# A change to a kernel

A Trainium2 kernel in Tile. Each change is traced through the code before it is run; then its result is given, and at the end why.

## The inputs

The reference program's inputs, by name, type and shape:

~~~text
x: float32 [4096, 64]
adj: float32 [4096, 4096]
L0_gnn_weight: float32 [64, 64]
L0_gnn_bias: float32 [64]
L1_gnn_W: float32 [64, 64]
L1_gnn_b: float32 [64]
L1_gnn_scale: float32 []
L1_gnn_Wq: float32 [64, 64]
L1_gnn_bq: float32 [64]
L1_gnn_scale_q: float32 []
L1_gnn_Wk: float32 [64, 64]
L1_gnn_bk: float32 [64]
L1_gnn_scale_k: float32 []
L1_gnn_att_bias: float32 []
L1_gnn_att_scale: float32 []
L2_gnn_W1: float32 [64, 64]
L2_gnn_wih1: float32 [192, 64]
L2_gnn_whh1: float32 [192, 64]
L2_gnn_bih1: float32 [192]
L2_gnn_bhh1: float32 [192]
L2_gnn_W2: float32 [64, 64]
L2_gnn_wih2: float32 [192, 64]
L2_gnn_whh2: float32 [192, 64]
L2_gnn_bih2: float32 [192]
L2_gnn_bhh2: float32 [192]
L3_gnn_W: float32 [64, 64]
~~~

## The kernel

This version passes the check below. Parts that the changes do not touch are left out, as marked.

~~~python
import math
from contextlib import ExitStack
import concourse.bass as bass
import concourse.tile as tile
from concourse import mybir
from concourse.masks import make_identity
from concourse._compat import with_exitstack
F32 = mybir.dt.float32
BF16 = mybir.dt.bfloat16
I32 = mybir.dt.int32
AF = mybir.ActivationFunctionType
ALU = mybir.AluOpType
AX = mybir.AxisListType
I16 = mybir.dt.int16
F8 = mybir.dt.float8e4
P = 128
D = 64
NH = 2
CW = 512
# ... lines 20 to 30 left out
def general_kernel(ctx: ExitStack, tc: tile.TileContext, t: dict, out: bass.AP):
    nc = tc.nc
    adjT = t["adjT"]
    N = adjT.shape[0]
    NB = N // P
# ... lines 36 to 38 left out
    const = ctx.enter_context(tc.tile_pool(name="const", bufs=1))
    keep = ctx.enter_context(tc.tile_pool(name="keep", bufs=1))
    adjp = ctx.enter_context(tc.tile_pool(name="adj", bufs=2))
# ... lines 42 to 45 left out
    accp = ctx.enter_context(tc.tile_pool(name="acc", bufs=1, space=bass.MemoryType.PSUM))
# ... lines 47 to 49 left out
    def load(name, shape, src):
        w = const.tile(shape, F32, name=name)
        nc.scalar.dma_start(w, src)
        return w
    def load_aug(name, w_src, b_src):
        w = const.tile([D + 1, w_src.shape[1]], F32, name=name)
        nc.scalar.dma_start(w[:D, :], w_src)
        nc.scalar.dma_start(w[D:D + 1, :], b_src)
        return w
    def load_scalar(name):
        s = t[name]
# ... lines 61 to 67 stand in the diff
        X.append(xh)
    ident = const.tile([P, P], F32, name="ident")
    make_identity(nc, ident)
    w0 = load("w0", [D, D], t["L0_w"])
    b0 = load("b0", [D, 1], t["L0_b"])
    w1 = load_aug("w1", t["L1_WT"], t["L1_b"])
# ... lines 74 to 80 left out
    w3 = load("w3", [D, D], t["L3_w"])
# ... lines 82 to 88 left out
    att_mul = const.tile([P, 1], F32, name="att_mul")
    nc.vector.reciprocal(att_mul, att_scale)
    nc.vector.tensor_scalar(att_mul, att_mul, 2.0, None, op0=ALU.mult)
    att_add = const.tile([P, 1], F32, name="att_add")
# ... lines 93 to 96 left out
    after = const.tile([P, P], F32, name="after")
    nc.vector.tensor_scalar(after, diff, 0.0, None, op0=ALU.is_gt)
# ... lines 99 to 106 left out
    def stat(name="st"):
        return small.tile([P, HB], F32, tag="st", name=name)
    def rows(s, w=D):
        return bcast(s[:, :, None], [P, HB, w])
    def sumsq(v, w=D):
        sq = nm_tile("sq")
# ... lines 113 to 124 left out
    def relu_ln(xh, dst):
        m = stat("mean")
        nc.vector.tensor_reduce(m, xh, AX.X, ALU.add)
        nc.vector.tensor_scalar(m, m, 1.0 / D, None, op0=ALU.mult)
        xc = nm_tile("xc")
        nc.vector.tensor_tensor(xc, xh, rows(m), ALU.subtract)
        v = sumsq(xc)
        nc.vector.tensor_scalar(v, v, 1.0 / D, LN_EPS, op0=ALU.mult, op1=ALU.add)
        nc.scalar.activation(v, v, AF.Sqrt)
        nc.vector.scalar_tensor_tensor(dst, xc, 0.0, rows(recip(v)), op0=ALU.max, op1=ALU.mult)
# ... lines 135 to 148 left out
    def fm_tile(name="fm", **kw):
        return feat.tile([D + 1, HN], F32, tag=kw.pop("tag", "fm"), name=name, **kw)
    def linear(fm, w, k):
        ps = wkp.tile([P, HB, D], F32, tag="wk", name="ps_l")
# ... lines 153 to 155 left out
    def to_nm(src, rows_in, slot, use):
        per = 1024 // slot
        for g in range(HB // per):
            ps = wkp.tile([P, per, slot], F32, tag="wk", name="ps_n")
            for j in range(per):
                b = g * per + j
                nc.tensor.transpose(ps[:, j, :rows_in], src[:rows_in, b * P:(b + 1) * P],
                                    ident[:rows_in, :rows_in])
            use(g * per, per, ps)
# ... lines 165 to 199 left out
    def evac_copy(m):
        def evac(h, accs):
            agg[h] = feat.tile([D + 2, HN], F32, tag="agg", name="agg", bufs=2)
            if m == D:
                nc.vector.memset(agg[h][D:D + 1, :], 1.0)
            for c in range(NCH):
                cols = slice(c * CW, (c + 1) * CW)
                if c % 2:
                    nc.vector.tensor_copy(agg[h][:m, cols], accs[c])
                else:
                    nc.scalar.activation(agg[h][:m, cols], accs[c], AF.Copy)
        return evac
    S = {}
    def s_tile(layer, h, w=D):
        s = keep.tile([P, HB, D + 2], F32, tag="S", name=f"S{layer}_{h}", bufs=4)
        S[layer, h] = s[:, :, :w]
# ... lines 216 to 218 left out
    def pre0(h):
        hn = nm_tile("h0")
        relu_ln(X[h], hn)
        fm = fm_tile("h0T")
        to_fm(hn, fm)
        nc.vector.tensor_copy(s_tile(0, h), linear(fm, w0, D))
    later = {}
    def weigh0(h, i, pair, s, a):
# ... lines 227 to 230 left out
        for j in (1, 0):
            first = i == 0 and j == 1
# ... lines 233 to 256 left out
        def add(g, n, ps):
            nc.vector.tensor_tensor(X[h][:, g:g + n, :], X[h][:, g:g + n, :], ps, ALU.add)
# ... lines 259 to 261 left out
    def lorentz(fm, w, es, dst, negate_time):
# ... lines 263 to 266 left out
        nc.vector.tensor_scalar(tm, tm, es, 1.1, op0=ALU.mult, op1=ALU.add)
        sq = sumsq(hs[:, :, 1:], D - 1)
# ... lines 269 to 276 left out
    def pre1(h):
        hn = nm_tile("h1")
        relu_ln(X[h], hn)
        fm = fm_tile("h1T")
# ... lines 281 to 314 left out
    def post1(h):
# ... lines 316 to 319 left out
        sq = nm_tile("sq1")
# ... lines 321 to 330 left out
    def source2(h, step, g, gT):
        G[step, h], GT[step, h] = g, gT
        to_fm(g, gT)
        nc.vector.tensor_copy(s_tile(2 + step, h), linear(gT, ggc_w[step][0], D))
# ... lines 335 to 338 left out
    def gates(h, step, dst):
        _, wih, whh = ggc_w[step]
# ... lines 341 to 362 left out
        g = nm_tile("g1", tag="g1", bufs=2)
# ... lines 364 to 375 left out
    def artanh(x):
        xc = stat("xc")
        nc.vector.tensor_scalar(xc, x, ARTANH_BOUND, None, op0=ALU.min)
# ... lines 379 to 381 left out
        nc.vector.scalar_tensor_tensor(q, xc, 1.0, q, op0=ALU.add, op1=ALU.mult)
# ... lines 383 to 390 left out
        nc.vector.scalar_tensor_tensor(p, p, 1.0, xc, op0=ALU.add, op1=ALU.mult)
        low = small.tile([P, HB], I32, tag="low", name="low", bufs=2)
        nc.vector.tensor_scalar(low, xc, 0.25, None, op0=ALU.is_lt)
# ... lines 394 to 402 left out
    def pre3(h):
        hn = nm_tile("h3")
        relu_ln(X[h], hn)
        fm = fm_tile("h3T")
# ... lines 407 to 418 left out
        g = recip(g)
        nc.vector.tensor_scalar(g, g, 2.0, None, op0=ALU.mult)
        s = s_tile(4, h, D + 2)
# ... lines 422 to 428 stand in the diff
        def take(g, n, ps):
            nc.scalar.activation(v[:, g:g + n, :], ps[:, :, :D], AF.Copy)
            nc.vector.tensor_copy(den[:, g:g + n], ps[:, :, D])
            nc.vector.tensor_copy(alpha[:, g:g + n], ps[:, :, D + 1])
        to_nm(agg[h], D + 2, P, take)
        sgn = stat("sgn")
# ... lines 435 to 462 left out
NQ = 4
QB = 8
CB = 4
ST = 6 * CB
W0 = float(2.0 ** 27)
ARTANH_POLY = (0.12665942141368103, 0.14198115009486945, 0.20001985304354072, 0.3333331767428446, 1.0000000001971052)
class Layout:
# ... lines 470 to 478 stand in the diff
    def __init__(self, e, dur, ins, outs, run, kinds=()):
        self.e, self.dur, self.ins, self.outs, self.run, self.kinds = e, dur, ins, outs, run, kinds
def names(*aps):
    return [a.tensor.name for a in aps if isinstance(a, bass.AP)]
class Weave:
    LAG = dict(P=0.4, D=0.08, A=0.08, G=0.1, S=3.0)
    def __init__(self):
        self.t = dict.fromkeys("PDAGS", 0.0)
        self.at, self.used = {}, {}
        self.banks = {1: [0.0] * 4, 2: [0.0] * 2}
        self.kind = {}
        self.work, self.back, self.width = [], [], 2
        self.late = 0.0
        self.quiet = False
        self.dma = 0.0
# ... lines 494 to 496 left out
    def ready(self, e, ins, outs=(), kinds=()):
# ... lines 498 to 502 left out
        for k in set(kinds):
            free = sorted(self.banks[k])
# ... lines 505 to 513 left out
    def take(self, kind, make):
        free = self.banks[kind]
# ... lines 516 to 518 left out
        ps = make()
        self.kind[ps.tensor.name] = kind
        return ps
    def free(self, ps):
        k = ps.tensor.name
        self.banks[self.kind.pop(k)].append(self.used[k][0])
    def land(self, k, dur):
        self.dma = max(self.dma, self.t["P"]) + dur
        self.at[k] = self.dma + 2.4, "S"
    def add(self, gen, back=False):
        piece = [gen, None]
        (self.back if back else self.work).append(piece)
        self.step(piece, None)
    def step(self, piece, result):
# ... lines 533 to 556 left out
    def wait(self, ins, outs):
        until = self.ready("P", ins, outs)
# ... lines 559 to 578 left out
    def force(self, back=False):
# ... lines 580 to 582 left out
    def until(self, key, done):
        while key not in done:
            self.force()
    def finish(self):
        while self.work:
            self.force()
TABLES = {AF.Sigmoid: 0, AF.Tanh: 0, AF.Ln: 1, AF.Exp: 2}
class Engine:
    def __init__(self, weave, e, real, later):
# ... lines 592 to 598 stand in the diff
    def __getattr__(self, name):
        fn, w = getattr(self.real, name), self.weave
        def call(*args, **kw):
            outs = names(args[0], kw.get("accum_out"))
            ins = names(*args[1:], *(v for k, v in kw.items() if k != "accum_out"))
            n = max(math.prod(a.shape[1:]) for a in args if isinstance(a, bass.AP))
# ... lines 605 to 607 left out
            def run():
                more = 0.0
                if name == "activation" and args[2] in TABLES:
                    more = 1.3 if w.table != TABLES[args[2]] else 0.0
                    w.table = TABLES[args[2]]
                w.book(self.e, dur + more, ins, outs)
                if name == "dma_start":
                    for k in outs:
                        w.land(k, 1.4 if "whole" in k else 0.8)
                return fn(*args, **kw)
# ... lines 618 to 624 left out
def fast_kernel(ctx: ExitStack, tc: tile.TileContext, t: dict, out: bass.AP, flag: bass.AP):
    nc = tc.nc
    adjT = t["adjT"]
    N = adjT.shape[0]
    NB = N // P
    L = Layout()
    const = ctx.enter_context(tc.tile_pool(name="fconst", bufs=1))
    b1p = ctx.enter_context(tc.tile_pool(name="fb1", bufs=8))
    b2p = ctx.enter_context(tc.tile_pool(name="fb2", bufs=20))
    b4p = ctx.enter_context(tc.tile_pool(name="fb4", bufs=6))
# ... lines 635 to 637 left out
    weave = Weave()
    free = weave.free
    def one(name):
        return weave.take(1, lambda: psp.tile([P, CW], F32, tag="one", name=name, bufs=4))
    def two(name):
        return weave.take(2, lambda: psp.tile([P, 2 * CW], F32, tag="two", name=name, bufs=2))
    def bank(kind, name):
        return one(name) if kind == 1 else two(name)[:, :CW]
    def b2(name, shape=(P, QB, D), dtype=F32):
        return b2p.tile(list(shape), dtype, tag="b2", name=name)
    def stat(name, n):
        return small.tile([P, ST], F32, tag="st", name=name)[:, :n]
    V, S_, G_, Y_ = (Engine(weave, e, real, False) for e, real in
# ... lines 651 to 666 stand in the diff
    ident = const.tile([P, P], F32, name="fident")
    make_identity(nc, ident)
    diff = b2("diff", (P, P))
    nc.gpsimd.iota(diff, pattern=[[-1, P]], base=0, channel_multiplier=1, allow_small_or_imprecise_dtypes=True)
    after = b2("after", (P, P))
    V.tensor_scalar(after, diff, 0.0, None, op0=ALU.is_gt)
    tri = const.tile([P, P], BF16, name="ftri")
    V.scalar_tensor_tensor(tri, ident, -MAX_NEIGH, after, op0=ALU.mult, op1=ALU.add)
# ... lines 675 to 696 stand in the diff
        r = stat("rc", v.shape[1])
        yield DV.reciprocal(r, v)
        return r
    def rsqrt(v):
        n = v.shape[1]
# ... lines 702 to 704 left out
        a, u, z = stat("nt", n), stat("nu", n), stat("ny", n)
# ... lines 706 to 708 left out
        yield DV.scalar_tensor_tensor(y, a, 5.0, y, op0=ALU.add, op1=ALU.mult)
        yield DV.tensor_tensor(a, y, y, ALU.mult)
# ... lines 711 to 722 stand in the diff
    def book_pe(o, lhsT, rhs, passes):
        k, m, n = lhsT.shape[0], math.prod(lhsT.shape[1:]), math.prod(rhs.shape[1:])
# ... lines 725 to 728 left out
        weave.book("P", dur + ((0.18 if passes == 4 else 0.115) if tiled != weave.tiled else 0.0), names(lhsT, rhs), names(o))
        weave.tiled = tiled
    def mm(o, lhsT, rhs, start=True, stop=True):
        weave.wait(names(lhsT, rhs), names(o))
        book_pe(o, lhsT, rhs, 4 if lhsT.dtype == F32 else 1)
        nc.tensor.matmul(o, lhsT, rhs, start=start, stop=stop, skip_group_check=True)
# ... lines 735 to 737 left out
    def PE(ins, run, dur, kinds=()):
        return Op("P", dur, names(*ins), (), run, kinds)
    def like(o, rhs):
        return o if len(rhs.shape) == 2 else o.rearrange("p (j n) -> p j n", n=rhs.shape[2])
    def transpose4(src, kind, dst):
        def run():
            ps = bank(kind, "ps_t")
            for j in range(4):
                turn4(ps[:, j * P:(j + 1) * P], src[:, 2 * j:2 * j + 2, :].rearrange("p t d -> p (t d)"))
            return ps
        ps = yield PE([src], run, 0.6, [kind])
        yield AC.activation(dst, ps, AF.Copy)
        free(ps)
    def linear4(fm, weights, kind):
        def run():
            ps = bank(kind, "ps_l")
            for j in range(4):
                mm(ps[:, j * P:(j + 1) * P], fm[:, j * P:(j + 1) * P], weights)
            return ps
# ... lines 757 to 795 stand in the diff
        def run():
            ps = bank(kind, "ps_n")
            for j in range(4):
                turn4(ps[:, j * P:(j + 1) * P], a[:, j * P:(j + 1) * P])
            return ps
        ps = yield PE([a], run, 0.7, [kind])
        return blocks(ps)
# ... lines 803 to 833 stand in the diff
            if j == 15:
                r = stat("odd", 1)
                yield DV.tensor_reduce(r, odd, AX.X, ALU.add)
                yield DV.tensor_tensor(odds, odds, r, ALU.add)
        def run():
            ps = two("flag_ps")
            mm(ps[:1, :1], odds, ones)
            return ps
# ... lines 842 to 870 stand in the diff
                return
            q, b, w0, w1 = waiting[0]
            if b == NB - 1:
                acc[q] = [one(f"acc{c}") for c in (0, 1)]
            for c in (0, 1):
                add_hm(acc[q], 0, b, c, w0[c], b == NB - 1)
            add_hm(acc[q], 0, b - 1, 0, w1[0], False)
            yield
            add_hm(acc[q], 0, b - 1, 1, w1[1], False)
            for i, wt in enumerate((w0, w1)):
                for c in (0, 1):
                    add_lo(acc[q], 0, b - i, c, wt[c], b - i == 0)
            waiting.pop(0)
# ... lines 884 to 896 stand in the diff
                w0 = turn(q, b)
                weave.draw()
                next(first, None)
                weave.draw()
                w1 = turn(q, b - 1)
                weave.draw()
# ... lines 903 to 916 stand in the diff
            for x in cnt:
                free(x)
        begin1()
        while waiting:
            for _ in sums():
                weave.draw()
    x_spill = {}
# ... lines 924 to 931 stand in the diff
    S1, kT = {}, {}
    def lorentz(hs, e):
        n = len(hs) * QB
        tm, ss = stat("tm", n), stat("ss", n)
        for i, h in enumerate(hs):
            part = slice(i * QB, (i + 1) * QB)
            sq = b2("sq")[:, :, :D - 1]
            yield AC.activation(sq, h[:, :, 1:], AF.Square)
            yield AC.activation(tm[:, part], h[:, :, 0], AF.Sigmoid)
            yield DV.tensor_reduce(ss[:, part], sq, AX.X, ALU.add)
            yield DV.tensor_scalar(tm[:, part], tm[:, part], e[i], 0.1, op0=ALU.mult, op1=ALU.add)
        t2, f = stat("t2", n), stat("f", n)
        yield DV.scalar_tensor_tensor(t2, tm, 2.0, tm, op0=ALU.add, op1=ALU.mult)
# ... lines 945 to 951 left out
    def pre1(q, X):
# ... lines 953 to 956 left out
        fm = b2("h1T", (P, CW))
        yield from transpose4(h, 1, fm)
        hs = b2("hs")
        ps = yield from linear4(fm, w("w1"), 1)
        yield DV.tensor_tensor(hs, blocks(ps), w("b1")[:, None, :].to_broadcast([P, QB, D]), ALU.add)
# ... lines 962 to 965 left out
        fm = b2("hlT", (P, CW))
        yield from transpose4(S1[q], 1, fm)
        hk, hq = b2("hk"), b2("hq")
        for g in range(2):
            def run():
                ps = one("ps_kq")
                for j in range(2):
                    mm(ps[:, j * 2 * P:(j + 1) * 2 * P], fm[:, (2 * g + j) * P:(2 * g + j + 1) * P], w("wkq"))
                return ps
# ... lines 975 to 999 left out
    def weigh(q, i, c):
        kb = kT[i // 4][:, (i % 4) * P:(i % 4 + 1) * P]
        ps = two("score").rearrange("p (j n) -> p j n", j=2)
        for j in range(2):
            half = slice(j * D, (j + 1) * D)
            mm(ps[:, j, :], kb[half, :], qd[q][c][half, :])
        g = b4p.tile([P, 2, CW], F32, tag="b4", name="sig")
        S_.activation(g, ps, AF.Sigmoid, bias=att_add, scale=att_mul)
# ... lines 1008 to 1017 left out
    def stream1():
        acc, behind = [], []
        def add(c, q, i, gs):
            if i == 0:
                acc.append(one(f"acc{c}"))
            for j in range(2):
                b = 2 * i + j
                mm(acc[c][j * D:(j + 1) * D, :], S1[b // QB][:, b % QB, :], gs[c][:, j, :],
                   start=i == 0, stop=i == NB // 2 - 1)
# ... lines 1027 to 1051 left out
    X = {}
    def post1(q, acc, kind):
        a = yield from evac(acc)
        X[q] = b2(f"X{q}")
        yield SY.dma_start(flat(X[q]), x_spill[q])
        sup = b2("sup")
        ps = yield from to_nm(a, kind)
        sq = b2("sq")
        yield AC.activation(sq, ps, AF.Square)
        yield AC.activation(sup, ps, AF.Copy)
        free(ps)
        s = stat("space", QB)
        yield DV.tensor_reduce(s, sq[:, :, 1:], AX.X, ALU.add)
        yield DV.tensor_tensor(s, s, sq[:, :, 0], ALU.subtract)
        a = stat("abs", QB)
        yield DV.tensor_scalar(a, s, -1.0, 1e-8, op0=ALU.mult, op1=ALU.max)
        yield DV.tensor_tensor(s, s, a, ALU.max)
        r = yield from rsqrt(s)
        yield DV.tensor_tensor(sup, sup, rows(r), ALU.mult)
# ... lines 1071 to 1086 stand in the diff
        mx = [b2(f"mx{c}", (P, CW)) for c in (0, 1)]
        xT = b2("xT", (P, CW))
        g = g_spill[step, q]
        Y_.dma_start(mx[0][lo, :], g[lo, :])
        Y_.dma_start(mx[1][hi, :], g[hi, :])
        Y_.dma_start(xT, g)
        state[step, q] = mx, xT
    def sum2(acc, layer, q, bs):
# ... lines 1095 to 1111 left out
    def layer2(step, post):
        layer = 2 + step
        pieces = [range(k * QB, (k + 1) * QB) for k in range(NQ)]
        accs = {}
        for k, bs in enumerate(pieces[:-1]):
            weave.until((layer, k), DONE)
            for q in (0, 1):
                if k == 0:
                    accs[q] = [one(f"acc{c}") for c in (0, 1)]
# ... lines 1121 to 1126 stand in the diff
            for bs in pieces[-1:] if q < 2 else pieces:
                sum2(accs[q], layer, q, bs)
            if step and q == NQ - 1:
                weave.quiet = True
            take2(q, step, accs.pop(q))
            weave.add(post(q))
    def take2(q, step, acc):
        lo, hi = slice(0, D), slice(D, P)
        mx = state[step, q][0]
        mt = b2("mt", (P, CW))
        for c, (own, other) in enumerate(((lo, hi), (hi, lo))):
            S_.activation(mt[other, :], acc[c][own, :], AF.Copy)
# ... lines 1139 to 1149 stand in the diff
            o = ps[0][:, half * CW:(half + 1) * CW]
            for c in (0, 1):
                k = (4 * c + i) * D
                mm(o[lo if c == 0 else hi, :], gw[:, k:k + D], mx[c])
        yield PE(mx, lambda: gate(rz, 0, 0), 0.9, [2, 2])
        yield PE(mx, lambda: gate(ih, 1, 2), 0.9, [2])
        r = b2("r", (P, CW))
        yield AC.activation(r, rz[0][:, :CW], AF.Sigmoid, bias=gate_b[:, 2 * step:2 * step + 1])
        yield PE(mx, lambda: gate(ih, 0, 3), 0.9)
# ... lines 1159 to 1161 left out
        free(ih[0])
        z = b2("z", (P, CW))
        yield AC.activation(z, rz[0][:, CW:], AF.Sigmoid, bias=gate_b[:, 2 * step + 1:2 * step + 2])
        free(rz[0])
        yield AC.activation(r, r, AF.Tanh, bias=gb[:, 2:3])
        yield DV.tensor_tensor(xT, xT, r, ALU.subtract)
        yield DV.tensor_tensor(xT, xT, z, ALU.mult)
        yield DV.tensor_tensor(xT, xT, r, ALU.add)
        return xT
# ... lines 1171 to 1177 stand in the diff
        kind = 1 if q < NQ - 1 else 2
        def run():
            ps = bank(kind, "ps_o")
            for j in range(4):
                turn4(ps[:, j * P:(j + 1) * P], o[:, j * P:(j + 1) * P])
            return ps
        ps = yield PE([o], run, 0.6, [kind])
        yield DV.scalar_tensor_tensor(X[q], blocks(ps), 0.0, X[q], op0=ALU.max, op1=ALU.add)
        free(ps)
        yield from pre3(q, kind)
    def lengths(s):
        yield DV.tensor_scalar(s, s, NORM_EPS2, None, op0=ALU.max)
# ... lines 1190 to 1198 left out
    def artanh2(x, between=()):
        nb = x.shape[1]
        xc = stat("axc", nb)
        yield DV.tensor_scalar(xc, x, ARTANH_BOUND, None, op0=ALU.min)
# ... lines 1203 to 1205 left out
        yield DV.scalar_tensor_tensor(q, xc, 1.0, q, op0=ALU.add, op1=ALU.mult)
# ... lines 1207 to 1209 left out
        yield DV.tensor_scalar(low, xc, 0.25, None, op0=ALU.is_lt)
# ... lines 1211 to 1221 left out
    def pre3(q, kind):
        hn = b2("h3")
        yield from relu_ln(X[q], hn)
        fm = b2("h3T", (P, CW))
        yield from transpose4(hn, kind, fm)
        ps = yield from linear4(fm, w("w3"), kind)
# ... lines 1228 to 1230 left out
        ss = stat("ss", 2 * QB)
        for i, v in enumerate((hn, mx)):
            sq = b2("sq")
# ... lines 1234 to 1240 left out
        yield DV.scalar_tensor_tensor(a, a, 0.5, c, op0=ALU.mult, op1=ALU.mult)
        yield DV.tensor_scalar(a, a, TANH_CLAMP, None, op0=ALU.min)
# ... lines 1243 to 1248 left out
        yield DV.scalar_tensor_tensor(a, a, 2.0, mr, op0=ALU.mult, op1=ALU.mult)
# ... lines 1250 to 1252 left out
        for c in range(2):
            half = slice(c * CB, (c + 1) * CB)
# ... lines 1255 to 1257 left out
            S3[q, c] = b2(f"S3_{q}_{c}", (P, CB, W3), BF16)
            vs.append((v, S3[q, c]))
            nc.gpsimd.memset(S3[q, c][:, :, 3 * e:], 1.0)
        for v, s in vs:
            yield AC.activation(s[:, :, :e], v, AF.Copy)
        for v, s in vs:
            yield DV.tensor_tensor(v, v, s[:, :, :e], ALU.subtract)
        for v, s in vs:
            yield AC.activation(s[:, :, e:2 * e], v, AF.Copy)
# ... lines 1267 to 1273 stand in the diff
            v = [two("acc3")] if place > 1 else [one("acc3") for _ in range(2)]
            dst[u] = lo, [x.rearrange("p (k n) -> p k n", n=256) for x in v]
        start, v = dst[u]
        for d in range(CB):
            o = v[0][:, d, :W3] if len(v) == 1 else v[d // 2][:, d % 2, :W3]
            cols = slice((u % 2) * CW + d * P, (u % 2) * CW + (d + 1) * P)
            for b in range(lo, hi):
                mm(o, A8[u // 2][b // 2][:, b % 2, cols], S3[b // QB, b % QB // CB][:, b % CB, :],
# ... lines 1282 to 1284 left out
    def layer3():
        half = NB // 2
# ... lines 1287 to 1294 left out
        for lo, hi in ((0, 1), (1, 2), (2, 3), (3, 4)):
# ... lines 1296 to 1300 left out
        weave.quiet = False
# ... lines 1302 to 1309 left out
        while weave.back:
# ... lines 1311 to 1314 left out
    group = []
    def summed(u, parts3, alone=False):
        group.append((u, parts3))
# ... lines 1318 to 1324 stand in the diff
        alpha = stat("alpha", CB)
        at = 0
        for ps in dst.pop(u)[1]:
            k = ps.shape[1]
            o = n65[:, at:at + k, :]
            S_.activation(o, ps[:, :, :e], AF.Copy)
            S_.activation(alpha[:, at:at + k], ps[:, :, 3 * e], AF.Copy)
            V.tensor_tensor(o, o, ps[:, :, e:2 * e], ALU.add)
            V.tensor_tensor(o, o, ps[:, :, 2 * e:3 * e], ALU.add)
# ... lines 1334 to 1339 left out
    def post3(parts3):
        nb = CB * len(parts3)
        sgn, den, ss = stat("sgn", nb), stat("den", nb), stat("ss", 2 * nb)
        part = [slice(i * CB, (i + 1) * CB) for i in range(len(parts3))]
        vs = [n65[:, :, :D] for u, (n65, al) in parts3]
        for h, v, (u, (n65, al)) in zip(part, vs, parts3):
# ... lines 1346 to 1348 left out
            sq = b2("sq")
# ... lines 1350 to 1361 left out
        def between():
            yield DV.tensor_tensor(ratio, n[:, nb:], r[:, :nb], ALU.mult)
            for h, v in zip(part, vs):
                yield DV.scalar_tensor_tensor(v, v, 0.0, rows(r[:, nb:][:, h]), op0=ALU.max, op1=ALU.mult)
        a = yield from artanh2(t, between())
        for h, (u, (n65, al)) in zip(part, parts3):
            yield DV.scalar_tensor_tensor(a[:, h], a[:, h], 0.25, al, op0=ALU.mult, op1=ALU.mult)
        yield DV.scalar_tensor_tensor(a, a, ARTANH_MAX, ratio, op0=ALU.min, op1=ALU.mult)
        yield AC.activation(a, a, AF.Tanh)
        for h, v, (u, (n65, al)) in zip(part, vs, parts3):
            yield DV.tensor_tensor(v, v, rows(a[:, h]), ALU.mult)
# ... lines 1373 to 1391 stand in the diff
def pack_consts(given):
    import numpy as np
    L = Layout()
    c = np.zeros((P, L.n), np.float32)
    def put(name, a, r=0, col=0):
        a = np.asarray(a, np.float32)
        s = L.at[name].start + col
        c[r:r + a.shape[0], s:s + a.shape[1]] = a
    def diag(name, a):
        put(name, a)
        put(name, a, D, a.shape[1])
    diag("w0", given("L0_gnn_weight"))
    diag("w1", given("L1_gnn_W").T)
    diag("wkq", np.concatenate([given("L1_gnn_Wk").T, given("L1_gnn_Wq").T], 1))
# ... lines 1406 to 1426 stand in the diff
                put(f"gb{i}", np.concatenate([b, b]).reshape(P, 1), 0, 3 * j + g)
    return c
def kernel(**inputs):
    import numpy as np
    import concourse.bacc as bacc
    from concourse.bass_utils import run_bass_kernel_spmd
    def given(name):
        return np.asarray(inputs[name])
    def row(name):
        return given(name).reshape(1, -1)
# ... lines 1437 to 1443 stand in the diff
        "L1_WkT": transposed("L1_gnn_Wk"), "L1_bk": row("L1_gnn_bk"), "L1_scale_k": row("L1_gnn_scale_k"),
        "L1_att_bias": row("L1_gnn_att_bias"), "L1_att_scale": row("L1_gnn_att_scale"),
        "L3_w": given("L3_gnn_W"),
    }
    for i in (1, 2):
        host[f"L2_W{i}"] = given(f"L2_gnn_W{i}")
        for g in ("ih", "hh"):
            host[f"L2_w{g}{i}T"] = transposed(f"L2_gnn_w{g}{i}")
# ... lines 1452 to 1455 left out
    for name, a in host.items():
        arrays[f"in_{name}"] = np.ascontiguousarray(a)
        aps[name] = nc.dram_tensor(f"in_{name}", a.shape, mybir.dt.from_np(a.dtype), kind="ExternalInput").ap()
    out = nc.dram_tensor("out_x", host["x"].shape, F32, kind="ExternalOutput").ap()
    with tile.TileContext(nc) as tc:
        with tc.tile_pool(name="flag", bufs=1) as flagp:
            flag = flagp.tile([1, 1], I32, name="flag")
            others = fast_kernel(tc, aps, out, flag)
# ... lines 1464 to 1467 stand in the diff
~~~

## The check

Each version is built for the chip and then run in the instruction-level simulator with its race detector on. The run must end, and the outputs must be finite and agree with the reference within bounds. A version can fail by a data race, a semaphore race, a deadlock, NaN or inf, wrong values, a read of memory that it has not written, or a refusal by the build. The simulator fills memory that was never written with NaN and refuses most reads of bytes that still belong to an earlier tile. Tile gives a tile its slot at its first write; tiles of one tag take their slots in the order in which the code first writes them, while other ready work may be reordered; a deadlock over slots is found when the kernel is built.

## Change 1, to the kernel above

~~~diff
--- before.py
+++ after.py
@@ -61,7 +61,7 @@
         return load(name + "_c", [P, 1],
                     bass.AP(tensor=s.tensor, offset=s.offset, ap=[[0, P], [1, 1]]))
     X = []
-    x_nm = t["x"].rearrange("(b p) d -> p b d", p=P)
+    x_nm = t["x"]
     for h in range(NH):
         xh = keep.tile([P, HB, D], F32, name=f"X{h}")
         nc.sync.dma_start(xh, x_nm[:, h * HB:(h + 1) * HB, :])
@@ -422,7 +422,7 @@
         nc.vector.tensor_tensor(s[:, :, :D], mx, rows(g), ALU.mult)
         nc.vector.tensor_scalar(s[:, :, D], g, -1.0, None, op0=ALU.add)
         nc.vector.memset(s[:, :, D + 1], 1.0)
-    out_nm = out.rearrange("(b p) d -> p b d", p=P)
+    out_nm = out
     def post3(h):
         v = nm_tile("num")
         den, alpha = stat("den"), stat("alpha")
@@ -470,9 +470,9 @@
     def __init__(self):
         self.n = 0
         self.at = {}
-        for name, width in (("w0", 2 * D), ("w1", 2 * D), ("wkq", 4 * D), ("gw1", 2 * D), ("gw2", 2 * D),
-                            ("w3", 2 * D), ("b1", D), ("bkq", 2 * D), ("b0", 1), ("gb1", 6), ("gb2", 6),
-                            ("scales", 5), ("g1", 8 * D), ("g2", 8 * D)):
+        for name, width in (("w0", 2 * D), ("w1", 2 * D), ("wkq", 4 * D), ("w3", 2 * D), ("b0", D), ("b1", D),
+                            ("bkq", 2 * D), ("gb1", 6), ("gb2", 6), ("scales", 5),
+                            ("g1", 8 * D), ("g2", 8 * D), ("m1", 5 * D), ("m2", 5 * D)):
             self.at[name] = slice(self.n, self.n + width)
             self.n += width
 class Op:
@@ -592,7 +592,7 @@
         self.weave, self.e, self.real, self.later = weave, e, real, later
     def cost(self, name, n):
         if self.e == "D":
-            return max(0.19, 0.13 + 1.09e-3 * n)
+            return max(0.19, 0.13 + (0.54e-3 if name == "tensor_copy" else 1.09e-3) * n)
         if self.e == "A":
             return 0.2 + 0.9e-3 * n
         return 0.25 + 2.2e-3 * n
@@ -651,16 +651,42 @@
                      (("D", nc.vector), ("A", nc.scalar), ("G", nc.gpsimd), ("S", nc.sync)))
     DV, AC, GP, SY = (Engine(weave, x.e, x.real, True) for x in (V, S_, G_, Y_))
     ctx.enter_context(tc.manual_schedule())
+    A8 = [[const.tile([P, 2, 2 * CW], F8, name=f"A{q}_{i}") for i in range(NB // 2)] for q in range(NQ)]
+    tiles = [(q, b) for q in range(NQ) for b in range(NB)[::-1]]
+    def direct(n):
+        return n < 2 or n % 8 == 5
+    whole, fresh = {}, []
+    def load0(n):
+        q, b = tiles[n]
+        a = adjT[b * P:(b + 1) * P, q * 2 * CW:(q + 1) * 2 * CW]
+        if direct(n):
+            whole[n] = b4p.tile([P, 2 * CW], F32, tag="b4", name="whole")
+            Y_.dma_start(whole[n], a)
+        else:
+            weave.land(A8[q][b // 2].tensor.name + "odd" * (b % 2), 1.45)
+            nc.gpsimd.dma_start(A8[q][b // 2][:, b % 2, :], a)
+    def cast0(n):
+        q, b = tiles[n]
+        a, o = whole.pop(n), A8[q][b // 2][:, b % 2, :]
+        if n < 2:
+            S_.activation(o[:, :CW], a[:, :CW], AF.Copy, saturate=False)
+            V.tensor_copy(o[:, CW:], a[:, CW:], saturate=False)
+        else:
+            V.tensor_copy(o, a, saturate=False)
+        fresh.append(a)
+        weave.at[o.tensor.name + "odd" * (b % 2)] = weave.at[o.tensor.name]
     W = const.tile([P, L.at["scales"].stop], F32, name="W")
-    x_nm = t["x"].rearrange("(b p) d -> p b d", p=P)
+    x_nm = t["x"]
     xq = {}
-    def load_x(q):
+    def load_x(q, eng):
         xq[q] = b2(f"x{q}")
-        Y_.dma_start(xq[q], x_nm[:, q * QB:(q + 1) * QB, :])
-        weave.at[xq[q].tensor.name] = 6.0 + 1.0 * (NQ - 1 - q), "S"
-    for q in range(NQ)[::-1]:
-        load_x(q)
-    S_.dma_start(W, t["consts"][:, :L.at["scales"].stop])
+        eng.dma_start(xq[q], x_nm[:, q * QB:(q + 1) * QB, :])
+    weave.dma = 0.5
+    load0(0)
+    load_x(3, Y_)
+    load0(1)
+    load_x(2, Y_)
+    load0(2)
     def w(name, a=0, b=None):
         s = L.at[name]
         return W[:, s.start + a:s.stop if b is None else s.start + b]
@@ -675,22 +701,25 @@
     upd = const.tile([P, P], BF16, name="fupd")
     V.tensor_scalar(upd, tri, -1.0, 1.0, op0=ALU.mult, op1=ALU.add)
     es = const.tile([P, 3], F32, name="es")
-    S_.activation(es, w("scales", 0, 3), AF.Exp)
     att_mul = const.tile([P, 1], F32, name="fatt_mul")
-    V.reciprocal(att_mul, w("scales", 4, 5))
-    V.tensor_scalar(att_mul, att_mul, 2.0, None, op0=ALU.mult)
     att_add = const.tile([P, 1], F32, name="fatt_add")
-    V.tensor_tensor(att_add, att_mul, w("scales", 3, 4), ALU.add)
     gate_b = const.tile([P, 4], F32, name="gate_b")
-    for i in (1, 2):
-        V.tensor_tensor(gate_b[:, 2 * i - 2:2 * i], w(f"gb{i}", 0, 2), w(f"gb{i}", 3, 5), ALU.add)
-    A8 = [[const.tile([P, 2, 2 * CW], F8, name=f"A{q}_{i}") for i in range(NB // 2)] for q in range(NQ)]
+    def constants():
+        yield AC.activation(es, w("scales", 0, 3), AF.Exp)
+        yield DV.reciprocal(att_mul, w("scales", 4, 5))
+        yield DV.tensor_scalar(att_mul, att_mul, 2.0, None, op0=ALU.mult)
+        yield DV.tensor_tensor(att_add, att_mul, w("scales", 3, 4), ALU.add)
+        for i in (1, 2):
+            yield DV.tensor_tensor(gate_b[:, 2 * i - 2:2 * i], w(f"gb{i}", 0, 2), w(f"gb{i}", 3, 5), ALU.add)
     def rows(s, width=D):
         return s[:, :, None].to_broadcast([P, s.shape[1], width])
-    def squares(v, nb=QB):
-        sq = b2("sq")[:, :nb, :v.shape[2]]
-        yield AC.activation(sq, v, AF.Square)
-        s = stat("ss", nb)
+    def squares(v, dve=False):
+        sq = b2("sq")[:, :v.shape[1], :v.shape[2]]
+        if dve:
+            yield DV.tensor_tensor(sq, v, v, ALU.mult)
+        else:
+            yield AC.activation(sq, v, AF.Square)
+        s = stat("ss", v.shape[1])
         yield DV.tensor_reduce(s, sq, AX.X, ALU.add)
         return s
     def recip(v):
@@ -711,12 +740,12 @@
         yield DV.scalar_tensor_tensor(a, a, -0.5 * (3.0 / 8.0) ** 3, v, op0=ALU.mult, op1=ALU.mult)
         yield DV.scalar_tensor_tensor(z, a, 1.5 * 3.0 / 8.0, y, op0=ALU.add, op1=ALU.mult)
         return z
-    def relu_ln(x, dst):
-        m = stat("mean", QB)
+    def relu_ln(x, dst, dve=False):
+        m = stat("mean", x.shape[1])
         yield DV.tensor_reduce(m, x, AX.X, ALU.add)
-        xc = b2("xc")
+        xc = b2("xc")[:, :x.shape[1]]
         yield DV.scalar_tensor_tensor(xc, rows(m), -1.0 / D, x, op0=ALU.mult, op1=ALU.add)
-        v = yield from squares(xc)
+        v = yield from squares(xc, dve)
         yield DV.tensor_scalar(v, v, 1.0 / D, LN_EPS, op0=ALU.mult, op1=ALU.add)
         r = yield from rsqrt(v)
         yield DV.scalar_tensor_tensor(dst, xc, 0.0, rows(r), op0=ALU.max, op1=ALU.mult)
@@ -757,39 +786,46 @@
         return (yield PE([fm], run, 0.9, [kind]))
     def flat(v):
         return v.rearrange("p b d -> p (b d)")
-    def split3(ps, scale, hm, lo):
-        yield AC.activation(hm[:, :, :D], ps, AF.Copy, scale=scale)
-        r = b2("rest")
+    def split3(ps, scale, hm, lo, psum=True, dve=False):
+        r = b2("rest")[:, :ps.shape[1]]
+        if dve:
+            yield DV.tensor_scalar(hm[:, :, :D], ps, scale, None, op0=ALU.mult)
+        else:
+            yield AC.activation(hm[:, :, :D], ps, AF.Copy, scale=scale)
         yield DV.scalar_tensor_tensor(r, ps, scale, hm[:, :, :D], op0=ALU.mult, op1=ALU.subtract)
-        free(ps)
-        yield AC.activation(hm[:, :, D:], r, AF.Copy)
+        if psum:
+            free(ps)
+        if dve:
+            yield DV.tensor_copy(hm[:, :, D:], r)
+        else:
+            yield AC.activation(hm[:, :, D:], r, AF.Copy)
         yield DV.tensor_tensor(lo, r, hm[:, :, D:], ALU.subtract)
     HM, LO = {}, {}
     DONE = set()
-    def parts(layer, q):
-        HM[layer, q] = b2(f"hm{layer}_{q}", (P, QB, 2 * D), BF16)
-        LO[layer, q] = b1p.tile([P, QB, D], BF16, tag="b1", name=f"lo{layer}_{q}")
-        return HM[layer, q], LO[layer, q]
+    def parts(layer, q, c=None):
+        key, n = ((layer, q), QB) if c is None else ((layer, q, c), CB)
+        HM[key] = b2(f"hm{layer}_{q}", (P, n, 2 * D), BF16)
+        LO[key] = b1p.tile([P, n, D], BF16, tag="b1", name=f"lo{layer}_{q}")
+        return HM[key], LO[key]
+    def source(layer, b):
+        key = layer, b // QB, b % QB // CB
+        return (key, b % CB) if key in HM else (key[:2], b % QB)
     def blocks(v):
         return v.rearrange("p (b d) -> p b d", d=D)
     def add_hm(acc, layer, b, c, rhs, first, last=False):
-        o = like(acc[c], rhs)
-        mm(o, HM[layer, b // QB][:, b % QB, :], rhs, start=first, stop=last)
+        key, i = source(layer, b)
+        mm(like(acc[c], rhs), HM[key][:, i, :], rhs, start=first, stop=last)
     def add_lo(acc, layer, b, c, rhs, last):
-        o = like(acc[c], rhs)[c * D:(c + 1) * D]
-        mm(o, LO[layer, b // QB][:, b % QB, :], rhs, start=False, stop=last)
-    def evac(acc, bias=None):
+        key, i = source(layer, b)
+        mm(like(acc[c], rhs)[c * D:(c + 1) * D], LO[key][:, i, :], rhs, start=False, stop=last)
+    def evac(acc):
         lo, hi = slice(0, D), slice(D, P)
         a, mt = b2("agg", (P, CW)), b2("mt", (P, CW))
         sides = ((lo, hi), (hi, lo))
         for ps, (own, other) in zip(acc, sides):
             yield AC.activation(mt[own, :], ps[other, :], AF.Copy)
         for ps, (own, other) in zip(acc, sides):
-            if bias is None:
-                yield DV.tensor_tensor(a[own, :], ps[own, :], mt[own, :], ALU.add)
-            else:
-                yield DV.scalar_tensor_tensor(a[own, :], ps[own, :], bias[own, :], mt[own, :],
-                                              op0=ALU.add, op1=ALU.add)
+            yield DV.tensor_tensor(a[own, :], ps[own, :], mt[own, :], ALU.add)
             free(ps)
         return a
     def to_nm(a, kind):
@@ -803,31 +839,31 @@
     def a8(q, b):
         v = A8[q][b // 2][:, b % 2, :].rearrange("p (j c n) -> p c j n", c=2, n=P)
         return lambda c: v[:, c]
-    def pre0(q):
-        h = b2("h0")
-        yield from relu_ln(xq[q], h)
-        fm = b2("h0T", (P, CW))
-        yield from transpose4(h, 1, fm)
-        yield from split3(blocks((yield from linear4(fm, w("w0"), 1))), W0, *parts(0, q))
-        DONE.add((0, q))
+    def pre0(q, c=None):
+        x = xq[q] if c is None else xq[q][:, c * CB:(c + 1) * CB]
+        h = b2("h0")[:, :x.shape[1]]
+        dve = q > 1
+        yield from relu_ln(x, h, dve)
+        yield from split3(h, W0, *parts(0, q, c), psum=False, dve=dve)
+        DONE.add((0, q) if c is None else (0, q, c))
     ones = const.tile([P, 1], F32, name="fones")
     V.memset(ones, 1.0)
     odd = const.tile([P, 16], F32, name="odd")
     odds = const.tile([P, 1], F32, name="odds")
     V.memset(odds, 0.0)
     V.memset(odd, 0.0)
-    lead = [13]
-    depth = [5]
+    lead = [13.0]
+    depth = [1]
     def checks():
-        todo = [(b, c) for c in range(NQ) for b in range(NB)]
+        todo = [(b, q) for n, (q, b) in enumerate(tiles) if not direct(n)]
         loaded, n = [], 0
-        while todo or loaded:
-            while todo and len(loaded) < depth[0] and not (loaded and weave.dma > weave.t["P"] + lead[0]):
+        while todo or loaded or fresh:
+            while (todo and len(loaded) < depth[0]
+                   and not (weave.dma > weave.t["P"] + lead[0] and (loaded or fresh))):
                 b, c = todo.pop(0)
-                a = b4p.tile([P, 2 * CW], F32, tag="b4", name="whole")
-                Y_.dma_start(a, adjT[b * P:(b + 1) * P, c * 2 * CW:(c + 1) * 2 * CW])
-                loaded.append(a)
-            a, j = loaded.pop(0), n % 16
+                loaded.append(b4p.tile([P, 2 * CW], F32, tag="b4", name="whole"))
+                Y_.dma_start(loaded[-1], adjT[b * P:(b + 1) * P, c * 2 * CW:(c + 1) * 2 * CW])
+            a, j = (fresh or loaded).pop(0), n % 16
             n += 1
             yield DV.scalar_tensor_tensor(a, a, 0.0, a, op0=ALU.not_equal, op1=ALU.not_equal,
                                           accum_out=odd[:, j:j + 1])
@@ -842,29 +878,29 @@
         ps = yield PE([odds], run, 0.3, [2])
         yield DV.tensor_copy(flag, ps[:1, :1])
         free(ps)
-    tiles = [(q, b) for q in range(NQ) for b in range(NB)[::-1]]
-    def load0(n):
-        if n < len(tiles):
-            q, b = tiles[n]
-            weave.land(A8[q][b // 2].tensor.name, 1.45)
-            nc.gpsimd.dma_start(A8[q][b // 2][:, b % 2, :], adjT[b * P:(b + 1) * P, q * 2 * CW:(q + 1) * 2 * CW])
     def stream0():
         cols = [slice(c * CW, (c + 1) * CW) for c in (0, 1)]
         cnt, acc, waiting = [], {}, []
         def turn(q, b):
             n = q * NB + NB - 1 - b
             a = a8(q, b)
+            weave.at[A8[q][b // 2].tensor.name] = weave.at[A8[q][b // 2].tensor.name + "odd" * (b % 2)]
             wt = b2("w", (P, 2 * CW), I16)
             for c in (0, 1):
                 if b < NB - 1:
                     before = a8(q, b + 1)(c)
                     mm(like(cnt[c], before), upd, before, start=False, stop=False)
                 mm(like(cnt[c], a(c)), tri, a(c), start=b == NB - 1, stop=b == 0)
-                if c == 0 or b % 2 == 0:
+                if c == 0 or b % 2 == 0 or n < 12:
                     S_.activation(wt[:, cols[c]], cnt[c], AF.Relu, scale=-128.0)
                 else:
                     V.tensor_scalar(wt[:, cols[c]], cnt[c], -128.0, 0.0, op0=ALU.mult, op1=ALU.max)
-            load0(n + 12)
+            if n + 12 < len(tiles) and not direct(n + 12):
+                load0(n + 12)
+            if n + 8 < len(tiles) and direct(n + 8):
+                load0(n + 8)
+            if n + 3 in whole:
+                cast0(n + 3)
             return [wt[:, x].bitcast(BF16) for x in cols]
         def sums():
             if not waiting:
@@ -884,13 +920,13 @@
             if b == 1:
                 weave.add(post0(q, acc.pop(q)))
         def here(item):
-            part = 0, item[1] // QB
+            part = source(0, item[1])[0]
             return part in DONE and weave.ready("P", names(LO[part])) <= weave.t["P"]
         for q in range(NQ):
             cnt[:] = [two(f"cnt{c}")[:, :CW] for c in (0, 1)]
             for b in range(1, NB, 2)[::-1]:
                 if len(waiting) > 3:
-                    weave.until((0, waiting[0][1] // QB), DONE)
+                    weave.until(source(0, waiting[0][1])[0], DONE)
                 first = second = iter(())
                 if waiting and (len(waiting) > 3 or here(waiting[0])):
                     first = second = sums()
@@ -903,14 +939,21 @@
                 next(second, None)
                 weave.draw()
                 waiting.append((q, b, w0, w1))
+                if q == 0 and b in (NB - 1, NB - 3):
+                    load_x((b - NB + 3) // 2, S_)
+                    weave.add(pre0((b - NB + 3) // 2))
+                if q == 0 and b == NB - 3:
+                    weave.add(checks(), back=True)
+                if q == 0 and b == NB - 9:
+                    S_.dma_start(W, t["consts"][:, :L.at["scales"].stop])
+                    weave.add(constants())
                 if len(waiting) > 2 and here(waiting[0]):
                     for _ in sums():
                         weave.draw()
                 if b == NB // 2 + 1:
-                    xq[q] = b2(f"x{q}")
-                    Y_.dma_start(xq[q], x_nm[:, q * QB:(q + 1) * QB, :])
+                    load_x(q, Y_)
                     if q == 0:
-                        weave.add(checks(), back=True)
+                        depth[0] = 2
                     if q == NQ - 1:
                         load1(0)
                         depth[0] = 2
@@ -924,8 +967,9 @@
     q_spill = {}
     def post0(q, acc):
         X = xq.pop(q)
-        a = yield from evac(acc, w("b0"))
-        ps = yield from to_nm(a, 1)
+        yield DV.tensor_tensor(X, X, w("b0")[:, None, :].to_broadcast([P, QB, D]), ALU.add)
+        a = yield from evac(acc)
+        ps = blocks((yield from linear4(a, w("w0"), 1)))
         yield DV.tensor_tensor(X, X, ps, ALU.add)
         free(ps)
         yield from pre1(q, X)
@@ -1071,16 +1115,16 @@
         yield DV.tensor_tensor(X[q], X[q], sup, ALU.add)
         g = b2("g0")
         yield from relu_ln(X[q], g)
+        yield from split3(g, 1.0, *parts(2, q), psum=False)
+        DONE.add((2, q))
         gT = b2("gT", (P, CW))
         yield from transpose4(g, kind, gT)
-        yield from source2(q, 0, gT, kind)
+        yield from spill2(q, 0, gT)
     g_spill = {}
-    def source2(q, step, gT, kind):
+    def spill2(q, step, gT):
         g_spill[step, q] = dram.tile([P, CW], F32, name=f"gs{step}_{q}")
         yield AC.dma_start(g_spill[step, q], gT)
-        ps = yield from linear4(gT, w(f"gw{step + 1}"), kind)
-        yield from split3(blocks(ps), 1.0, *parts(2 + step, q))
-        DONE.add((2 + step, q))
+        DONE.add(("spill", step, q))
     state = {}
     def load2(step, q):
         lo, hi = slice(0, D), slice(D, P)
@@ -1121,6 +1165,7 @@
                 sum2(accs[q], layer, q, bs)
         weave.until((layer, NQ - 1), DONE)
         for q in range(NQ):
+            weave.until(("spill", step, q), DONE)
             load2(step, q)
             if q > 1:
                 accs[q] = [one(f"acc{c}") for c in (0, 1)]
@@ -1139,11 +1184,29 @@
         for c, (own, other) in enumerate(((lo, hi), (hi, lo))):
             V.tensor_tensor(mx[c][other, :], acc[c][other, :], mt[other, :], ALU.add)
             free(acc[c])
+    gate_w = []
+    def load_gates(step):
+        g, m = b2(f"g{step}", (P, 8 * D)), b2(f"m{step}", (P, 5 * D))
+        gate_w.append(g)
+        Y_.dma_start(g, t["consts"][:, L.at[f"g{step + 1}"]])
+        Y_.dma_start(m, t["consts"][:, L.at[f"m{step + 1}"]])
+        def run():
+            ps = two("ps_g")
+            mm(ps[:, :3 * D], m[:, :2 * D], m[:, 2 * D:])
+            return ps
+        ps = yield PE([m], run, 0.4, [2])
+        for c, half in enumerate((slice(D, P), slice(0, D))):
+            o = g[half, 4 * c * D:(4 * c + 4) * D]
+            yield AC.activation(o[:, :2 * D], ps[half, :2 * D], AF.Copy)
+            yield AC.activation(o[:, 3 * D:], ps[half, 2 * D:3 * D], AF.Copy)
+        free(ps)
+        DONE.add(("gates", step))
     def gates(q, step):
         lo, hi = slice(0, D), slice(D, P)
         mx, xT = state.pop((step, q))
         gw, gb = gate_w[step], w(f"gb{step + 1}")
         rz, ih = [None], [None]
+        assert ("gates", step) in DONE
         def gate(ps, half, i):
             if ps[0] is None:
                 ps[0] = two("rz" if ps is rz else "ih")
@@ -1171,7 +1234,10 @@
     def post2a(q):
         x = yield from gates(q, 0)
         yield AC.activation(x, x, AF.Relu)
-        yield from source2(q, 1, x, 1 if q < NQ - 1 else 2)
+        ps = yield from to_nm(x, 1 if q < NQ - 1 else 2)
+        yield from split3(ps, 1.0, *parts(3, q))
+        DONE.add((3, q))
+        yield from spill2(q, 1, x)
     def post2b(q):
         o = yield from gates(q, 1)
         DONE.add(("gates", q))
@@ -1267,7 +1333,7 @@
         for v, s in vs:
             yield DV.tensor_tensor(s[:, :, 2 * e:3 * e], v, s[:, :, e:2 * e], ALU.subtract)
         DONE.add((4, q))
-    out_nm = out.rearrange("(b p) d -> p b d", p=P)
+    out_nm = out
     dst = {}
     def sum3(u, place, lo, hi):
         if u not in dst:
@@ -1318,7 +1384,7 @@
         if alone or len(group) == 3:
             weave.add(post3(group[:]))
             group.clear()
-    out_nm = out.rearrange("(b p) d -> p b d", p=P)
+    out_nm = out
     def take3(u, more=None):
         e = D + 1
         n65 = b2("n65", (P, CB, e))
@@ -1373,19 +1439,20 @@
             x = X[u // 2][:, (u % 2) * CB:(u % 2 + 1) * CB, :]
             yield DV.tensor_tensor(x, x, v, ALU.add)
             yield SY.dma_start(out_nm[:, u * CB:(u + 1) * CB, :], x)
-    weave.dma = 5.2
-    for n in range(12):
-        load0(n)
-    for q in range(NQ)[::-1]:
-        weave.add(pre0(q))
+    for n in range(3, 12):
+        if n < 8 or not direct(n):
+            load0(n)
+    for n in range(2):
+        cast0(n)
+    for c in (1, 0):
+        weave.add(pre0(NQ - 1, c))
+    weave.add(pre0(NQ - 2))
     stream0()
     lead[0] = math.inf
     stream1()
     depth[0] = 4
-    gate_w = []
     for step in range(2):
-        gate_w.append(b2(f"g{step}", (P, 8 * D)))
-        Y_.dma_start(gate_w[step], t["consts"][:, L.at[f"g{step + 1}"]])
+        weave.add(load_gates(step))
         layer2(step, post2b if step else post2a)
     others = layer3()
     return others
@@ -1406,21 +1473,16 @@
     diag("w3", given("L3_gnn_W"))
     put("b1", np.broadcast_to(given("L1_gnn_b"), (P, D)))
     put("bkq", np.broadcast_to(np.concatenate([given("L1_gnn_bk"), given("L1_gnn_bq")]), (P, 2 * D)))
-    for r in (0, D):
-        put("b0", given("L0_gnn_bias").reshape(D, 1), r)
+    put("b0", np.broadcast_to(given("L0_gnn_bias"), (P, D)))
     for i, name in enumerate(("scale", "scale_q", "scale_k", "att_bias", "att_scale")):
         put("scales", np.broadcast_to(given("L1_gnn_" + name).reshape(1, 1), (P, 1)), 0, i)
     for i in (1, 2):
-        diag(f"gw{i}", given(f"L2_gnn_W{i}"))
+        wt = given(f"L2_gnn_W{i}").T
         ih, hh = given(f"L2_gnn_wih{i}").T, given(f"L2_gnn_whh{i}").T
+        put(f"m{i}", np.concatenate([wt, wt, ih], 1))
         for par in range(2):
-            x, m = (0, D) if par == 0 else (D, 0)
-            for g, (wm, wx) in enumerate(((0, 0), (1, 1), (None, 2), (2, None))):
-                col = (4 * par + g) * D
-                if wm is not None:
-                    put(f"g{i}", ih[:, wm * D:(wm + 1) * D], m, col)
-                if wx is not None:
-                    put(f"g{i}", hh[:, wx * D:(wx + 1) * D], x, col)
+            for g in range(3):
+                put(f"g{i}", hh[:, g * D:(g + 1) * D], par * D, (4 * par + g) * D)
         for j, name in enumerate(("bih", "bhh")):
             for g in range(3):
                 b = given(f"L2_gnn_{name}{i}")[g * D:(g + 1) * D]
@@ -1437,7 +1499,7 @@
     def transposed(name):
         return np.ascontiguousarray(given(name).T)
     host = {
-        "x": given("x"), "adjT": transposed("adj"),
+        "x": np.ascontiguousarray(given("x").reshape(-1, P, D).transpose(1, 0, 2)), "adjT": transposed("adj"),
         "L0_w": given("L0_gnn_weight"), "L0_b": given("L0_gnn_bias").reshape(-1, 1),
         "L1_WT": transposed("L1_gnn_W"), "L1_b": row("L1_gnn_b"), "L1_scale": row("L1_gnn_scale"),
         "L1_WqT": transposed("L1_gnn_Wq"), "L1_bq": row("L1_gnn_bq"), "L1_scale_q": row("L1_gnn_scale_q"),
@@ -1464,4 +1526,4 @@
             with tc.If(others > 0):
                 general_kernel(tc, aps, out)
     r = run_bass_kernel_spmd(nc, [arrays], core_ids=[0])
-    return r.results[0]["out_x"]
+    return r.results[0]["out_x"].transpose(1, 0, 2).reshape(-1, D)
~~~

### Trace

1. The hunks, in order.
- `x_nm`, `out_nm` (both kernels) lose their rearrange; the host sends `x` as [P, NB, D] and turns the output back.
- `Layout`: `gw1`, `gw2` go, `b0` becomes D wide, `m1`, `m2` (5D each) come after `g2`.
- `Engine.cost`: timing model only.
- `A8`, `tiles`, `load0` move up; new `direct`, `cast0` (F32 `whole`, tag b4, cast to F8 by ScalarE/VectorE); the `W` load moves into `stream0`.
- `es`, `att_mul`, `att_add`, `gate_b` are written in the generator `constants`.
- `squares`, `relu_ln`, `split3`: `dve` forms and variable block count.
- `parts`, `source`: half-quarter keys; tag b1 gets one more tile.
- `evac` loses its bias; `pre0` aggregates `h` itself; `post0` applies `w0` and `b0` afterwards.
- `checks` consumes `fresh` tiles; `turn` issues loads and casts.
- Layer 2: `spill2`, `load_gates` (tiles `g`, `m` in b2, PSUM tag two), `post2a` through `to_nm`.
- `pack_consts`: new `m{i}`, new `g{i}` contents.

2. Layout of `x`. NB = NQ·QB = 16·2 is wrong; NQ·QB = 4·8 = 32, so N = 4096 and `tiles` has 128 entries. `reshape(-1, P, D).transpose(1, 0, 2)` puts node b·128+p at [p, b], the same as `(b p) d -> p b d`. `out` takes `host["x"].shape`, and the last line inverts the transpose.

3. Is every `A8` half loaded once? `direct(n)` holds for 0, 1, 5, 13, 21, …, 125. The prologue loads 0, 1, 2, then 3–7 and 8–11 (none of 8–11 is direct). `turn` n loads non-direct n+12, which covers 12–127, and direct n+8: 13 at n=5, 125 at n=117. Casts: 0 and 1 in the prologue, 5 at n=2, 13 at n=10, 125 at n=122. Each cast is traced three turns before its reader. `turn` computes n = q·32+31−b, which matches `tiles`. The key `name + "odd"*(b%2)` is set by `land` or `cast0` before `turn` reads it.

4. `cast0` operands. ScalarE Copy and VectorE `tensor_copy` go from SBUF F32 to SBUF F8; the skill lets a 1-byte operand start anywhere. Whether both builders take `saturate=False` is not printed, and the Trainium skill does not say. Adjacency values 0 and 1 are exact in fp8, and `checks` overwrites `a` only after `fresh.append(a)`, traced after the cast.

5. Slots of tag b4 (bufs=6), with `tc.manual_schedule()` entered. `whole[0]`, `whole[1]`, `whole[5]` are live from the prologue. `checks` starts after the pair b=29 (n=2, 3), when `fresh` holds those three. `whole[13]` arrives at n=5, and `depth` 1 allows one `loaded`: five of six. From b=17 `depth` is 2, with at most one uncast `whole`; while no `sig` tile is live, four unconsumed `fresh` tiles would be needed to overflow. `fresh` is popped first, so, from an empty `fresh`, this needs `checks` starved for about 24 turns. The draw policy is left out. The loop exit `todo or loaded or fresh` could end early only if `todo` emptied before the last direct tile was cast; `lead` = 13 throttles the loads during `stream0`. A missed tile costs a check, not a value, though the count of 128 decides whether `j == 15` folds the last sums.

6. Who writes `W` before its first read? The DMA and `constants` are traced at q=0, b=23. `pre0` no longer reads `W`: `W0` is the float 2^27. The next readers are in `post0(0)`, added only when the pair b=1 of quarter 0 is summed, after b=23. `es` is read in `lorentz` after that. `weave.add` steps `constants` to its first operation; the six operations are drawn over eleven further pairs, by a policy that is left out. `g{i}`, `m{i}` lie beyond `scales.stop` and are loaded separately.

7. Does the reload of `xq` disturb `pre0`? At b=31, (31−32+3)//2 = 1; at b=29, 0. So `load_x(1)`, `load_x(0)` each precede their `pre0`, and `weave.add` steps the generator at once, binding `x = xq[q]`. The reload `load_x(0, Y_)` at b=17 makes a new tile and only rebinds the dictionary. Quarters 3 and 2 are loaded in the prologue.

8. `source` and `DONE`. For b=31 the key is (0,3,1), index 3; b=27 gives (0,3,0). If `parts` has not yet run, `source` falls back to (0,3), which never enters `DONE`. `here` then returns False, which is harmless. `weave.until` with that key would never find it in `DONE`. If no pair has been summed before, it is first called when `waiting` has four pairs, at b=23, for b=31. `pre0(3,1)` reaches `parts` after `relu_ln`, some thirteen operations. It was added first in the prologue and has eight turns plus `weave.wait` inside every `mm`. For (0,3,0) the call concerns b=27, two sums later. This is a trace-time risk resting on omitted lines. For q<3 the fallback key is the right one.

9. Tag b1 (bufs=8). Layer 0 now has five `LO` tiles, layers 2 and 3 four each. Layer 0's are dead after `stream0`; layer 2's begin in `post1`; layers 2 and 3 together give eight, as before.

10. Layer 0 values. `acc[c]` holds hi sums on partitions 0–63 and mid on 64–127, lo added on half c. `evac` gives `a` rows c·64.. for blocks of parity c, columns (j n). `linear4(a, w0)` with diagonal `w0` yields [n, (c d)] per j, so block 2j+c, the order `to_nm` gave. Aggregation and `w0` commute. `b0` is added to `X` node-major, broadcast over P as packed. In the `dve` form `hm` is BF16 SBUF, written before `r` reads it.

11. Gates. `m` = [Wᵀ, Wᵀ, ihᵀ] on rows 0–63, zeros below, so K=128 adds nothing spurious. `mm` gives W·ihᵀ on both partition halves, 192 fp32 columns, 768 bytes, inside one bank. For c=0, `mx[0]` has x on lo and the aggregate on hi; half hi gets slots 0, 1 (r, z) and slot 3 (n), slot 2 stays zero from the DMA. That matches the old table `(0,0),(1,1),(None,2),(2,None)`. `hh` goes to rows par·D, slots 0–2, as before. The copies follow the DMA into `g` as tracked writes to one tile.

12. Key collision. `load_gates` adds `("gates", step)`; `post2b` adds `("gates", q)`. After both loads `("gates",0)` and `("gates",1)` are set early. Any `weave.until(("gates", q))` in `layer3` is in omitted lines. Such a wait would return early for q=0, 1; real data is gated by `(4, q)`, which `pre3` sets later. The assert in `gates` holds for step 1 only if `load_gates(1)` finished before `post2b(0)` is added; `post2b` cannot fake it for q=0.

13. Spills. `load2` now waits for `("spill", step, q)`, so `g_spill` is written in trace order first. In `post2a`, `to_nm` returns a `blocks` view of the same tensor, which `split3` frees by name; `x` stays live until the spill. `m` adds one short-lived b2 tile, and `pre0` drops `fm`, against 20 slots.

14. Weighing. No printed line gives a certain fault: loads, casts, `W` and both algebraic moves close. The open risks are a slot deadlock in b4 or b2 under the fixed order, the fallback key of step 8, and the early `("gates", q)` keys. The riskiest new access is the read of `g` in `gates`, closed by `assert ("gates", step) in DONE`. The forecast is a pass, with a deadlock the next most likely.

Verdict before the run: it passes the check (chance of passing: 62 in 100).

### Result

The version passed the check.

## Why change 1 passed

A near version deadlocked:

~~~text
DeadlockException: Deadlock detected!
Tile whole_431 (needed by I-432, InstDMACopy from kernel.py::617) is waiting for a slot of tag 'b4' of pool 'fb4' (bufs=6); all of that tag's slots are held by whole_146, whole_150, whole_181, whole_186, whole_265, whole_350.
If the tiles on a line above must be live at the same time, raise bufs= for their tag or give some of them another tag.
  line 1520, in kernel: with tile.TileContext(nc) as tc:
~~~

From that version to this one:

~~~diff
--- before.py
+++ after.py
@@ -593,5 +593,5 @@
     def cost(self, name, n):
         if self.e == "D":
-            return max(0.19, 0.13 + 1.09e-3 * n)
+            return max(0.19, 0.13 + (0.54e-3 if name == "tensor_copy" else 1.09e-3) * n)
         if self.e == "A":
             return 0.2 + 0.9e-3 * n
@@ -655,5 +655,5 @@
     tiles = [(q, b) for q in range(NQ) for b in range(NB)[::-1]]
     def direct(n):
-        return n < 2 or n % 4 == 3
+        return n < 2 or n % 8 == 5
     whole, fresh = {}, []
     def load0(n):
@@ -673,5 +673,5 @@
             V.tensor_copy(o[:, CW:], a[:, CW:], saturate=False)
         else:
-            S_.activation(o, a, AF.Copy, saturate=False)
+            V.tensor_copy(o, a, saturate=False)
         fresh.append(a)
         weave.at[o.tensor.name + "odd" * (b % 2)] = weave.at[o.tensor.name]
@@ -854,5 +854,5 @@
     V.memset(odd, 0.0)
     lead = [13.0]
-    depth = [2]
+    depth = [1]
     def checks():
         todo = [(b, q) for n, (q, b) in enumerate(tiles) if not direct(n)]
@@ -900,6 +900,6 @@
             if n + 8 < len(tiles) and direct(n + 8):
                 load0(n + 8)
-            if n + 2 in whole:
-                cast0(n + 2)
+            if n + 3 in whole:
+                cast0(n + 3)
             return [wt[:, x].bitcast(BF16) for x in cols]
         def sums():
@@ -943,4 +943,6 @@
                     load_x((b - NB + 3) // 2, S_)
                     weave.add(pre0((b - NB + 3) // 2))
+                if q == 0 and b == NB - 3:
+                    weave.add(checks(), back=True)
                 if q == 0 and b == NB - 9:
                     S_.dma_start(W, t["consts"][:, :L.at["scales"].stop])
@@ -952,5 +954,5 @@
                     load_x(q, Y_)
                     if q == 0:
-                        weave.add(checks(), back=True)
+                        depth[0] = 2
                     if q == NQ - 1:
                         load1(0)
~~~

The weakest place is tag `b4` (`bufs=6`). Each direct tile `whole` holds a slot from `load0` through `cast0` until `checks` pops it from `fresh` and reads it for the last time.

The message states the wait: `whole_431` needs a slot of tag `b4` and all six are held. A full tag is a deadlock only when no slot can be freed before the waiting tile gets one.

In the near version `direct` was `n < 2 or n % 4 == 3`, and `checks` was first added at `b == NB // 2 + 1`, after turn 15. The prologue loaded direct tiles 0, 1, 3 and 7, turn 3 loaded 11 and turn 7 loaded 15. That makes six holders. Turn 11 then asked for tile 19, the seventh. The reads that free a slot are in `checks`, so all of them were traced after turn 15, later than that load. Which later instruction closes the cycle under `tc.manual_schedule()` is not shown by the printed lines. The six holders in the message are likely those six tiles, and `whole_431` is likely tile 19.

This version thins the set to `n % 8 == 5` and adds `checks` at `b == NB - 3`, after turn 3. Only tiles 0, 1 and 5 are live then. Tile 13 comes at turn 5, and `depth = [1]` caps `loaded` at one, so the early peak is five of six. Either edit alone: not run. The pass is a simulator result only.

On a chip. No chip run of this version is shown, and a pass in the simulator leaves that open.

The trace in hindsight. Step 5 decided it: three `whole` tiles, tile 13 and one `loaded` give five of six once `checks` starts at b=29.

Step 3 is too wide at "Each cast is traced three turns before its reader". That holds for the casts inside `turn`; tiles 0 and 1 are cast in the prologue, just before turns 0 and 1 read them.

Steps 5, 6, 8 and 12 rested on the left-out draw policy and `layer3` lines, and step 4 on the unprinted `saturate=False`. The pass settles these for this build: no slot deadlock in `b4` or `b2`, no `until` on a key that never enters `DONE`, the assert held, and the casts were accepted.

To carry over. When a change makes loaded tiles wait for a consumer that is traced later in a manually scheduled kernel, count the tiles of that tag allocated before the consumer's first trace point against `bufs`.
